# A change to a kernel

A Trainium2 kernel in raw Bass. Each change is traced through the code before it is run; then its result is given, and at the end why.

## The inputs

The reference program's inputs, by name, type and shape:

~~~text
x: float32 [16, 128, 512]
ctx_1024: float32 [16, 2048, 512]
L0_xattn_wq: float32 [512, 512]
L0_xattn_bq: float32 [512]
L0_xattn_wk: float32 [512, 512]
L0_xattn_bk: float32 [512]
L0_xattn_wv: float32 [512, 512]
L0_xattn_bv: float32 [512]
L0_xattn_wo: float32 [512, 512]
L0_xattn_bo: float32 [512]
L0_attn_in_proj_w: float32 [2048, 512]
L0_attn_conv_w: float32 [1024, 4]
L0_attn_conv_b: float32 [1024]
L0_attn_x_proj_w: float32 [64, 1024]
L0_attn_dt_proj_w: float32 [1024, 32]
L0_attn_dt_proj_b: float32 [1024]
L0_attn_A_log: float32 [1024, 16]
L0_attn_D: float32 [1024]
L0_attn_out_proj_w: float32 [512, 1024]
L0_attn_mlp_w1: float32 [2048, 512]
L0_attn_mlp_b1: float32 [2048]
L0_attn_mlp_w2: float32 [512, 2048]
L0_attn_mlp_b2: float32 [512]
L0_attn_norm1_w: float32 [512]
L0_ffn_cond: float32 [4, 2048, 256]
L0_ffn_mask: float32 [4, 2048]
L0_ffn_W_shared: float32 [512, 512]
L0_ffn_W_expert: float32 [512, 512]
L0_ffn_W_gate: float32 [512, 7]
L0_ffn_bias: float32 [512]
~~~

## The kernel

This version passes the check below. Parts that the changes do not touch are left out, as marked.

~~~python
from contextlib import ExitStack
import numpy as np
import concourse.bass as bass
from concourse import mybir
F32 = mybir.dt.float32
F32R = mybir.dt.float32r
ALU = mybir.AluOpType
ACT = mybir.ActivationFunctionType
AX = mybir.AxisListType
P = 128
LN_EPS = 1e-5
RMS_EPS = 1e-6
class Chain:
    def __init__(self, eng, sem):
        self.eng, self.sem, self.base, self.n = eng, sem, 0, 0
# ... lines 16 to 24 left out
def cross_attention(nc, x, wq_t, bq, ctx_t, wk_t, wv_t, bk, bv, bo, q_dram, attn_dram, x_dram, heads):
# ... lines 26 to 43 left out
    group = 4
    q_steps = batches // group
    T = group * queries
    assert q_steps == 4 and x.shape == (batches, queries, width)
    with ExitStack() as ctx:
        def sb(name, shape, dt=F32):
            return ctx.enter_context(nc.sbuf_tensor(name, shape, dt))
        def sem(name):
            return ctx.enter_context(nc.semaphore(name))
# ... lines 53 to 67 left out
        ident = sb("a_ident", [P, P])
# ... lines 69 to 116 left out
        def block_cols(s):
            return slice(s * block_keys, (s + 1) * block_keys)
        def head_rows(j):
            return slice(j * hd, (j + 1) * hd)
# ... lines 121 to 175 left out
        def _(pool):
            pool.memset(ident[:], 0.0).then_inc(ident_ready, 1)
# ... lines 178 to 180 left out
            pool.affine_select(out=ident[:], in_=ident[:], compare_op=ALU.not_equal, fill=1.0, base=0,
# ... lines 182 to 188 left out
            for i in range(q_steps):
# ... lines 190 to 196 left out
                pool.tensor_tensor(x_sb[i % 2], x_sb[i % 2], bo_rows.unsqueeze(1).to_broadcast([P, group, width]),
# ... lines 198 to 202 left out
        def _(act):
            act.sem_inc(v_ready, chunks)
            def high_queries(i):
                for b in range(group):
                    act.wait_ge(turned, i * group + b + 1)
                    act.copy(xn_hi[i % 2][:, :, b * P:(b + 1) * P],
                             turned_ps[:, b, :].rearrange("p (k t) -> p k t", t=P)).then_inc(xn_hi_ready, 1)
            def take_queries(i, g):
# ... lines 211 to 213 left out
                act.activation(q_out[:, :, g, :], q_ps[:, g % 2, :].rearrange("p (b t) -> p b t", t=P),
                               ACT.Identity, bias=bq_sb[:, g:g + 1]).then_inc(q_ready, 1)
# ... lines 216 to 224 left out
            def batch(i):
                for s in range(blocks):
                    n = i * blocks + s
                    for g in range(chunks):
                        act.wait_ge(proj_ready, n * 2 * chunks + g + 1)
                        act.activation(k_hi[:, g, block_cols(s)], proj[:, g % 2, :], ACT.Identity,
                                       bias=bk_sb[:, g:g + 1]).then_inc(k_hi_ready, 1)
                    for r in range(per_block):
# ... lines 233 to 237 left out
                        act.copy(v_sb[:, s * per_block + r, :], value_bank(s, r)).then_inc(v_ready, 1)
                for t in range(tiles):
# ... lines 240 to 246 left out
                    if t == 0:
                        act.wait_ge(proj_ready, (i + 1) * blocks * 2 * chunks)
                        act.copy(v_sb[:, tiles - 1, :], value_bank(blocks - 1, per_block - 1)).then_inc(v_ready, 1)
# ... lines 250 to 252 left out
        def _(dve):
# ... lines 254 to 257 left out
            dve.tensor_copy(ident_r[:], ident[:])
# ... lines 259 to 267 left out
            def normalise(i):
# ... lines 269 to 280 left out
                for b in range(group):
                    ins = dve.tensor_scalar(xn[:, b, :], x_sb[i % 2][:, b, :], moments[:, b, 0:1],
                                            rstd[:, b:b + 1], ALU.subtract, ALU.mult)
                ins.then_inc(xn_ready, 1)
            def low_queries(i):
                for b in range(group):
                    cols = slice(b * P, (b + 1) * P)
# ... lines 288 to 322 left out
            def divide(i, g):
                n = i * chunks + g
                qs = slice(g * queries, (g + 1) * queries)
# ... lines 326 to 331 left out
                dve.tensor_tensor(out_sb[:, g, :], o_acc[:, qs], out_sb[:, g, :], ALU.mult).then_inc(normalised, 1)
                dve.wait_ge(normalised, n + 1)
                dve.tensor_tensor(out_sb[:, g, :], out_sb[:, g, :], bv_sb[:, g:g + 1].to_broadcast([P, queries]),
# ... lines 335 to 377 left out
        def _(pe):
            pe.sem_inc(pv_done, 2)
            pe.wait_ge(ident_ready, 6)
            def turn_queries(i):
                pe.wait_ge(xn_ready, i + 1)
                for b in range(group):
                    if i > 0:
                        pe.wait_ge(xn_lo_ready, (i - 1) * group + b + 1)
                    for k in range(chunks):
                        ins = pe.transpose(turned_ps[:, b, k * P:(k + 1) * P], xn[:, b, k * P:(k + 1) * P],
                                           ident[:])
                    ins.then_inc(turned, 1)
            def project_queries(i, g):
                if i * chunks + g >= 2:
                    pe.wait_ge(q_ready, i * chunks + g - 1)
                cols = slice(g * P, (g + 1) * P)
# ... lines 394 to 424 left out
            def project_k(i, s, g, first):
# ... lines 426 to 435 left out
                gs = slice(g * P, (g + 1) * P)
# ... lines 437 to 440 left out
            def project_v(i, s, r, part=None):
# ... lines 442 to 450 left out
                rs = slice(r * P, (r + 1) * P)
# ... lines 452 to 468 left out
            def turn_neg_max(i):
                pe.wait_ge(pad_ready, i + 1)
                for g in range(chunks):
                    ins = pe.transpose(misc[:, g * P:(g + 1) * P],
                                       neg_max_pad[:, g * row_tiles:(g + 1) * row_tiles, :].rearrange(
                                           "p j d -> p (j d)"), ident[:])
                ins.then_inc(pad_turned, 1)
            def score_tile(i, t):
                ts = slice(t * P, (t + 1) * P)
# ... lines 478 to 485 left out
                for j in range(row_tiles):
                    pe.matmul(banks[j], ident_r[head_rows(j), j * hd:j * hd + 1].to_broadcast([hd, P]),
# ... lines 488 to 497 left out
            def values(i, t):
# ... lines 499 to 501 left out
                for g in range(chunks):
                    for j in range(row_tiles):
                        h = g * row_tiles + j
                        ins = pe.matmul(o_acc[head_rows(j), g * queries:(g + 1) * queries],
# ... lines 506 to 508 left out
                                        skip_group_check=True, tile_position=(0, j * hd))
# ... lines 510 to 554 left out
def mamba(nc, x, attn_dram, wo_t, w_in_t, conv_w, conv_b, w_x_t, w_dt_t, dt_b, a_log, d_skip,
          w_out_t, norm_w, x1_dram, zm_dram):
    batches, seq, width = x.shape
    inner = w_out_t.shape[0]
    taps = conv_w.shape[2]
    rank = w_dt_t.shape[0]
    states = a_log.shape[2]
    chunks, inner_chunks = width // P, inner // P
    group = 2
    steps = batches // group
    T = group * seq
    pairs = inner_chunks // 2
    SG = 2
    groups = states // SG
    units = groups * pairs
    rows = rank + 2 * states
    half = inner_chunks // 2
    LAST_PAIR_AT = units - groups
    assert seq == P and inner_chunks == 2 * chunks == 8 and rows == 64 and pairs == 4 and taps == 4
    assert steps % 2 == 0 and rank % 32 == 0
    PE_HEADS, PE_OUT_LAST, PE_TURN, PE_IN_X, PE_X, PE_DT = (0, 3), 1, 7, (9, 10, 11, 13), 19, (21, 23)
    PE_IN_Z, PE_OUT = (14, 15, 16, 17, 20, 22, 24, 25), (27, 29, 31)
    POOL_DT_U1, POOL_DT_H1, POOL_DT_U2, POOL_DT_U3, POOL_RSTD, POOL_OUT = 0, 2, 4, 5, 7, 9
    POOL_LOW = (28, 31)
    POOL_DT_H0 = 30
# ... lines 580 to 586 stand in the diff
        def sb(name, shape, dt=F32):
            return ctx.enter_context(nc.sbuf_tensor(name, shape, dt))
        def psum(name, shape):
            return ctx.enter_context(nc.psum_tensor(name, shape, F32))
        def sem(name):
            return ctx.enter_context(nc.semaphore(name))
        wo = sb("b_wo", [P, chunks, width])
        w_in = sb("b_w_in", [P, chunks, 2 * inner])
        w_x = sb("b_w_x", [P, inner_chunks, rows])
        w_dt = sb("b_w_dt", [rank + 1, inner])
        w_out = sb("b_w_out", [P, inner_chunks, width])
        norm_sb = sb("b_norm", [P, width])
        conv_w_sb, conv_b_sb = sb("b_conv_w", [P, inner_chunks, taps]), sb("b_conv_b", [P, inner_chunks])
# ... lines 600 to 605 stand in the diff
        xn_t = sb("b_xn_t", [P, chunks, T])
        u = sb("b_u", [P, 2, inner_chunks, T])
        gate = sb("b_gate", [P, 2, inner_chunks, T])
        bc_rows = sb("b_bc_rows", [rows, T])
        dt_low = sb("b_dt_low", [rank + 1, T])
        dt = sb("b_dt", [P, 2, inner_chunks, T])
        dt_u = sb("b_dt_u", [P, inner_chunks, T])
        bc = sb("b_bc", [P, groups, 2, SG, T])
        mix = sb("b_mix", [P, group, width])
        spare = sb("b_spare", [P, group * width])
        zeros = sb("b_zeros", [P, SG * 2 * group])
        drive = sb("b_drive", [P, 4, SG, 2, T])
        stats, moments = sb("b_stats", [P, group, 6]), sb("b_moments", [P, group, 2])
        eps_ln, eps_rms = sb("b_eps_ln", [P, group]), sb("b_eps_rms", [P, group])
        minus_half = sb("b_minus_half", [P, group])
        wait_taker = sb("b_wait_taker", [P, 1])
        shift_ln, pool_wait_taker = sb("b_shift_ln", [P, group]), sb("b_pool_wait_taker", [P, 1])
        rstd, out_rstd, mean_sq = sb("b_rstd", [P, group]), sb("b_out_rstd", [P, group]), sb("b_mean_sq", [P, group])
        e_neg = (x1[:].rearrange("p b d -> p (b d)"), mix[:].rearrange("p b d -> p (b d)"))
        e_round = (attn[:].rearrange("p b g t -> p (b g t)"), spare[:])
        squares = spare[:, 0:width]
        decay = psum("b_decay", [P, 2, SG * 2 * T])
        y_ps = psum("b_y", [P, 512])
        work = psum("b_work", [P, 3, 512])
        ready = sem("b_ready")
        a_ready, diag_ready = sem("b_a_ready"), sem("b_diag_ready")
        wo_loaded, loaded = sem("b_wo_loaded"), sem("b_loaded")
        x_half_loaded, z_half_loaded = sem("b_x_half_loaded"), sem("b_z_half_loaded")
        attn_loaded, x_loaded = sem("b_attn_loaded"), sem("b_x_loaded")
        o_ready, x1_ready, x1_stored = sem("b_o_ready"), sem("b_x1_ready"), sem("b_x1_stored")
# ... lines 636 to 641 stand in the diff
        bc_loaded = [sem(f"b_bc_loaded_{g}") for g in range(groups)]
        dt_product, t_taken = sem("b_dt_product"), sem("b_t_taken")
        abs_ready, exp_ready, rounded = sem("b_abs_ready"), sem("b_exp_ready"), sem("b_rounded")
        low_ready, log_ready, log_added = sem("b_low_ready"), sem("b_log_ready"), sem("b_log_added")
        dt_ready, dt_u_ready = sem("b_dt_ready"), sem("b_dt_u_ready")
        decay_ready = sem("b_decay_ready")
        drive_ready = sem("b_drive_ready")
        scanned = sem("b_scanned")
        y_part = sem("b_y_part")
        summed = sem("b_summed")
        y_ready = sem("b_y_ready")
        out_ready, sum_ready = sem("b_out_ready"), sem("b_sum_ready")
        squared, weighted, zm_ready, zm_stored = (sem("b_squared"), sem("b_weighted"), sem("b_zm_ready"),
                                                  sem("b_zm_stored"))
        moments_ready, rstd_ready, out_rstd_ready = sem("b_moments_ready"), sem("b_rstd_ready"), sem("b_out_rstd")
        shift_ready = sem("b_shift_ready")
        dve_order = sem("b_dve_order")
        block = ctx.enter_context(nc.Block())
        attn_v = attn_dram.rearrange("(s b) p g t -> s p b g t", b=group)
        x_v, x1_v, zm_v = (t.rearrange("(s b) t d -> s t b d", b=group) for t in (x, x1_dram, zm_dram))
        def by_batch(tokens):
            return tokens.rearrange("p (b t) -> p b t", t=seq)
        def dt_half(par, h):
            return dt[:, par, h * half:(h + 1) * half, :].rearrange("p c t -> p (c t)")
        def x_bank(n):
            return n % 3
# ... lines 668 to 678 left out
        def _(sp):
# ... lines 680 to 684 left out
            for part in range(2):
                cols = slice(part * inner, (part + 1) * inner)
                sp.dma_start(w_in[:, :, cols], w_in_v[:, :, cols]).then_inc((x_half_loaded, z_half_loaded)[part], 16)
                if part == 0:
                    sp.dma_start(conv_w_sb[:], conv_w).then_inc(x_half_loaded, 16)
                    sp.dma_start(conv_b_sb[:], conv_b).then_inc(x_half_loaded, 16)
# ... lines 691 to 740 left out
        X_HALF_LOADED, Z_HALF_LOADED, LOADED = 3 * 16, 16, 7 * 16
        @block.gpsimd
        def _(pool):
            pool.memset(ident[:], 0.0).then_inc(ready, 1)
            pool.wait_ge(ready, 1)
            pool.affine_select(out=ident[:], in_=ident[:], compare_op=ALU.not_equal, fill=1.0, base=0,
# ... lines 747 to 758 left out
            def norm_rstd(j):
# ... lines 760 to 762 left out
                pool.tensor_tensor(shift_ln[:], moments[:, :, 0], rstd[:], ALU.mult).then_inc(shift_ready, 1)
                pool.wait_ge(shift_ready, j * 2 + 1)
                pool.tensor_tensor(shift_ln[:], zeros[:, 0:group], shift_ln[:], ALU.subtract).then_inc(shift_ready, 1)
            def weigh_out(t):
                pool.wait_ge(squared, (t + 1) * group)
                make_rstd(t, out_rstd, mean_sq[:], eps_rms, out_rstd_ready)
                pool.tensor_tensor(mix[:], mix[:], norm_sb[:].unsqueeze(1).to_broadcast([P, group, width]),
                                   ALU.mult).then_inc(weighted, 1)
            def rounding_error(j, h):
                pool.wait_ge(exp_ready, j * 2 + h + 1)
                pool.tensor_tensor(pool_wait_taker[:], zeros[:, 0:1], zeros[:, 0:1], ALU.add)
                pool.tensor_scalar(e_round[h], e_neg[h], 1.0, -1.0, ALU.add, ALU.add).then_inc(rounded, 1)
                pool.wait_ge(rounded, j * 2 + h + 1)
                pool.tensor_tensor(e_neg[h], e_neg[h], e_round[h], ALU.subtract).then_inc(low_ready, 1)
            def make_dt(j, par, h):
                pool.wait_ge(log_ready, j * 2 + h + 1)
                pool.tensor_tensor(dt_half(par, h), dt_half(par, h), e_round[h], ALU.add).then_inc(log_added, 1)
                pool.wait_ge(log_added, j * 2 + h + 1)
                pool.tensor_tensor(dt_half(par, h), dt_half(par, h), e_neg[h], ALU.add).then_inc(dt_ready, 1)
            def make_dt_u(j, par, p):
                pool.wait_ge(dt_ready, j * 2 + p // 2 + 1)
                pool.wait_ge(u_ready, j + 1)
                pair = slice(2 * p, 2 * p + 2)
                pool.tensor_tensor(dt_u[:, pair, :], dt[:, par, pair, :], u[:, par, pair, :],
# ... lines 787 to 792 stand in the diff
                                   ALU.mult).then_inc(diag_ready, 1)
            def body(i, par, first, last):
                j = i + 1
                for m in range(units):
                    p, g = m // groups, m % groups
                    if g == 0:
                        pool.wait_ge(dt_u_ready, i * pairs + p + 1)
                    if p == 0:
                        pool.wait_ge(bc_loaded[g], i * 32 + 32)
                    pool.wait_ge(summed, i * units + m + 1)
                    pool.tensor_tensor(
                        drive[:, m % 4], dt_u[:, 2 * p:2 * p + 2, :].unsqueeze(1).to_broadcast([P, SG, 2, T]),
                        bc[:, g, 0].unsqueeze(2).to_broadcast([P, SG, 2, T]), ALU.mult
                    ).then_inc(drive_ready, 1)
                    if m == POOL_DT_U1:
                        make_dt_u(i, par, 1)
                    if m == POOL_DT_H1:
                        make_dt(i, par, 1)
                    if m == POOL_DT_U2:
                        make_dt_u(i, par, 2)
                    if m == POOL_DT_U3:
                        make_dt_u(i, par, 3)
# ... lines 815 to 826 left out
        def _(act):
# ... lines 828 to 833 left out
                    act.wait_ge(squared, t * group + b + 1)
            def scale_out(t):
                act.wait_ge(weighted, t + 1)
                for b in range(group):
                    ins = act.activation(mix[:, b, :], mix[:, b, :], ACT.Copy, scale=out_rstd[:, b:b + 1])
                ins.then_inc(zm_ready, 1)
            def layernorm(j, par):
                act.wait_ge(shift_ready, j * 2 + 2)
                for b in range(group):
                    ins = act.activation(xn[:, par, b, :], x1[:, b, :], ACT.Identity, bias=shift_ln[:, b:b + 1],
                                         scale=rstd[:, b:b + 1])
                ins.then_inc(xn_ready, 1)
            def take_turned(j):
                for b in range(group):
                    act.wait_ge(turned, j * group + b + 1)
                    act.copy(xn_t[:, :, b * P:(b + 1) * P],
                             work[:, b, :].rearrange("p (k t) -> p k t", t=P)).then_inc(xn_t_ready, 1)
            def tap(j, par, n):
                act.wait_ge(x_product, j * pairs + n + 1)
                for cc in range(2):
                    c = 2 * n + cc
# ... lines 855 to 865 stand in the diff
                act.copy(gate[:, par, 2 * n:2 * n + 2, :],
                         work[:, z_bank(n), :].rearrange("p (c t) -> p c t", t=T)).then_inc(z_taken, 1)
            def silu_gate(j, par):
                act.wait_ge(z_taken, (j + 1) * pairs)
                act.activation(gate[:, par], gate[:, par], ACT.Silu).then_inc(gate_ready, 1)
            def take_dbc(j, first):
                act.wait_ge(dbc_product, j + 1)
                if not first:
                    act.wait_ge(bc_stored, j * 16)
                act.copy(dt_low[0:rank, :], work[0:rank, 0, 0:T])
                act.copy(bc_rows[rank:rows, :], work[rank:rows, 0, 0:T]).then_inc(dbc_ready, 1)
            def take_t(j, par, h):
                act.wait_ge(dt_product, j * 2 + h + 1)
                if h == 0:
                    act.wait_ge(x1_stored, (j + 1) * 16)
                else:
                    act.wait_ge(zm_stored, (j + 1) * 16)
                both = work[:, 0:2, :].rearrange("p r c -> p (r c)")
                act.activation(e_neg[h], both, ACT.Abs).then_inc(abs_ready, 1)
                act.activation(dt_half(par, h), both, ACT.Relu).then_inc(t_taken, 1)
            def exp_of_abs(j, h):
                act.wait_ge(abs_ready, j * 2 + h + 1)
                act.activation(e_neg[h], e_neg[h], ACT.Exp, scale=-1.0).then_inc(exp_ready, 1)
            def log(j, h):
                act.wait_ge(low_ready, j * 2 + h + 1)
                act.activation(e_round[h], e_round[h], ACT.Ln, bias=1.0).then_inc(log_ready, 1)
            def front(j, par):
# ... lines 893 to 900 stand in the diff
                take_z(j, par, 0)
                take_dbc(j, True)
                take_t(j, par, 0)
                exp_of_abs(j, 0)
                take_t(j, par, 1)
                exp_of_abs(j, 1)
                log(j, 0)
                act.wait_ge(a_ready, 2)
            def body(i, par, first, last):
                j = i + 1
                for m in range(units):
                    p, g = m // groups, m % groups
                    act.wait_ge(y_part, i * units + m + 1)
                    if m % (units // 2) == 0:
                        act.wait_ge(dt_ready, i * 2 + p // 2 + 1)
                    slot = decay[:, m % 2].rearrange("p (q t) -> p q t", t=seq)
                    act.copy(slot[:, :, 0], zeros[:])
                    for s in range(SG):
                        for cc in range(2):
                            c, q = 2 * p + cc, (s * 2 + cc) * group
                            ins = act.activation(slot[:, q:q + group, 1:], by_batch(dt[:, par, c, :])[:, :, 1:], ACT.Exp,
                                                 scale=a_neg[:, c, g * SG + s:g * SG + s + 1])
                    ins.then_inc(decay_ready, 1)
                    if m == ACT_LOG1:
                        log(i, 1)
                    if first:
                        if m in ACT_FIRST_Z:
                            take_z(i, par, 1 + ACT_FIRST_Z.index(m))
                        if m == ACT_FIRST_GATE:
                            silu_gate(i, par)
                    else:
                        if m == ACT_SQUARES:
                            take_squares(i - 1)
                        if m == ACT_SCALE:
                            scale_out(i - 1)
                    if last:
                        continue
                    if m == ACT_XN:
# ... lines 939 to 946 stand in the diff
                        take_dbc(j, False)
                    if m in ACT_ABS:
                        take_t(j, 1 - par, ACT_ABS.index(m))
                    if m in ACT_EXP:
                        exp_of_abs(j, ACT_EXP.index(m))
                    if m == ACT_LOG0:
                        log(j, 0)
                    if m in ACT_Z:
                        take_z(j, 1 - par, ACT_Z.index(m))
                    if m == ACT_GATE:
                        silu_gate(j, 1 - par)
            def finish():
# ... lines 959 to 965 stand in the diff
            dve.sem_inc(y_part, 2)
            dve.sem_inc(y_ready, 1)
            dve.wait_ge(ready, 7)
            def add_heads(j, b, bank):
                if b == 0:
                    dve.wait_ge(x_loaded, j * 16 + 16)
                dve.wait_ge(o_ready, j * group + b + 1)
                dve.tensor_tensor(x1[:, b, :], work[:, bank, :], x1[:, b, :], ALU.add).then_inc(x1_ready, 1)
                dve.wait_ge(x1_ready, j * group + b + 1)
                chain(dve.bn_stats(stats[:, b, :], x1[:, b, :]))
                dve.memset(wait_taker[:], 0.0)
                dve.bn_aggr(moments[:, b, :], stats[:, b, :]).then_inc(moments_ready, 1)
            def convolve(j, par, n):
                dve.wait_ge(tap_ready, j * pairs + n + 1)
                for shift in range(1, taps):
                    for cc in range(2):
                        c = 2 * n + cc
                        out = by_batch(u[:, par, c, :])[:, :, shift:]
                        src = by_batch(work[:, x_bank(n), cc * T:(cc + 1) * T])[:, :, 0:seq - shift]
                        ins = dve.scalar_tensor_tensor(out, src, conv_w_sb[:, c, taps - 1 - shift:taps - shift], out,
                                                       ALU.mult, ALU.add)
                    if shift < taps - 1:
                        chain(ins)
                ins.then_inc(x_taken, 1)
            def rounding_error(j, h):
                dve.wait_ge(exp_ready, j * 2 + h + 1)
                dve.tensor_scalar(e_round[h], e_neg[h], 1.0, -1.0, ALU.add, ALU.add).then_inc(rounded, 1)
                dve.wait_ge(rounded, j * 2 + h + 1)
                dve.tensor_tensor(e_neg[h], e_neg[h], e_round[h], ALU.subtract).then_inc(low_ready, 1)
            def first_dt(j, par):
                dve.wait_ge(log_ready, j * 2 + 1)
                dve.tensor_tensor(dt_half(par, 0), dt_half(par, 0), e_round[0], ALU.add).then_inc(log_added, 1)
                dve.wait_ge(log_added, j * 2 + 1)
                dve.tensor_tensor(dt_half(par, 0), dt_half(par, 0), e_neg[0], ALU.add).then_inc(dt_ready, 1)
                dve.wait_ge(dt_ready, j * 2 + 1)
                dve.wait_ge(u_ready, j + 1)
                dve.tensor_tensor(dt_u[:, 0:2, :], dt[:, par, 0:2, :], u[:, par, 0:2, :], ALU.mult
                                  ).then_inc(dt_u_ready, 1)
            def end_pair(i, par, p):
                dve.wait_ge(summed, i * units + (p + 1) * groups + 4)
                dve.wait_ge(gate_ready, i + 1)
                pair = slice(2 * p, 2 * p + 2)
                dve.tensor_tensor(gate[:, par, pair, :], y_ps[:].rearrange("p (c t) -> p c t", t=T),
                                  gate[:, par, pair, :], ALU.mult).then_inc(y_ready, 1)
            def add_input(t, par, last):
                dve.wait_ge(zm_stored, t * 16 + 32)
                dve.wait_ge(xn_ready, t + 1)
                if not last:
                    dve.wait_ge(dt_ready, t * 2 + 4)
                for b in range(group):
                    dve.wait_ge(out_ready, t * group + b + 1)
                    dve.tensor_tensor(mix[:, b, :], work[:, b, :], xn[:, par, b, :], ALU.add).then_inc(sum_ready, 1)
            def front(j, par):
                chain.base, chain.n = 0, 0
# ... lines 1020 to 1026 stand in the diff
                for h in range(2):
                    rounding_error(j, h)
                first_dt(j, par)
                assert chain.n == FRONT_LINKS
            def body(i, par, first, last):
                j = i + 1
                chain.base, chain.n = (i + 1) * FRONT_LINKS, 0
                for m in range(units):
                    p, g = m // groups, m % groups
                    dve.wait_ge(decay_ready, i * units + m + 1)
                    dve.wait_ge(drive_ready, i * units + m + 1)
                    dve.tensor_tensor_scan(decay[:, m % 2], decay[:, m % 2],
                                           drive[:, m % 4].rearrange("p n c t -> p (n c t)"),
                                           0.0, ALU.mult, ALU.add).then_inc(scanned, 1)
                    if g == 0:
                        if p > 0:
                            end_pair(i, par, p - 1)
                        elif not first:
                            end_pair(i - 1, 1 - par, pairs - 1)
                    dve.wait_ge(scanned, i * units + m + 1)
                    if p == 0:
                        dve.wait_ge(bc_loaded[g], i * 32 + 32)
                    dve.tensor_tensor(drive[:, m % 4],
                                      decay[:, m % 2].rearrange("p (n c t) -> p n c t", c=2, t=T),
                                      bc[:, g, 1].unsqueeze(2).to_broadcast([P, SG, 2, T]),
                                      ALU.mult).then_inc(y_part, 1)
                    if not first and m == DVE_SUM:
# ... lines 1054 to 1056 left out
                    if m in DVE_X1:
                        add_heads(j, DVE_X1.index(m), 2)
                    if m in DVE_CONV:
                        convolve(j, 1 - par, DVE_CONV.index(m))
                if not last:
                    assert chain.n == FRONT_LINKS, chain.n
            def finish():
                end_pair(steps - 1, 1, pairs - 1)
# ... lines 1065 to 1067 left out
        def _(pe):
# ... lines 1069 to 1071 left out
            def project_heads(j, b, first):
                if b == 0:
                    pe.wait_ge(attn_loaded, j * 16 + 16)
                    if not first:
                        pe.wait_ge(z_taken, j * pairs)
                elif not first:
                    pe.wait_ge(x1_ready, j * group + 1)
                for g in range(chunks):
                    ins = pe.matmul(work[:, 2 - b if first else 2, :], attn[:, b, g, :], wo[:, g, :], start=(g == 0),
                                    stop=(g == chunks - 1))
                ins.then_inc(o_ready, 1)
            def turn(j, par):
                pe.wait_ge(xn_ready, j + 1)
                for b in range(group):
                    for k in range(chunks):
                        ins = pe.transpose(work[:, b, k * P:(k + 1) * P], xn[:, par, b, k * P:(k + 1) * P], ident[:])
                    ins.then_inc(turned, 1)
            def project_in(bank, cc, col):
                for k in range(chunks):
                    ins = pe.matmul(work[:, bank, cc * T:(cc + 1) * T], w_in[:, k, col:col + P],
                                    xn_t[:, k, :], start=(k == 0), stop=(k == chunks - 1))
                return ins
            def project_in_x(j, n):
# ... lines 1095 to 1108 stand in the diff
                if cc == 1:
                    ins.then_inc(z_product, 1)
            def project_x(j, par):
                pe.wait_ge(u_ready, j + 1)
                for c in range(inner_chunks):
                    ins = pe.matmul(work[0:rows, 0, 0:T], w_x[:, c], u[:, par, c, :],
                                    start=(c == 0), stop=(c == inner_chunks - 1))
                ins.then_inc(dbc_product, 1)
            def project_dt(j, h):
                if h == 0:
                    pe.wait_ge(dbc_ready, j + 1)
                    pe.wait_ge(z_taken, j * pairs + 1)
                else:
                    pe.wait_ge(t_taken, j * 2 + 1)
                for c in range(half):
                    col = (h * half + c) * P
                    ins = pe.matmul(work[:, c // 2, (c % 2) * T:(c % 2 + 1) * T], w_dt[:, col:col + P],
                                    dt_low[:], start=True, stop=True)
                ins.then_inc(dt_product, 1)
            def project_out(i, par, p, last):
                pe.wait_ge(y_ready, i * pairs + p + 2)
                if p == 0:
                    pe.wait_ge(t_taken, (i + (1 if last else 2)) * 2)
                for b in range(group):
                    for c in (2 * p, 2 * p + 1):
                        ins = pe.matmul(work[:, b, :], gate[:, par, c, b * P:(b + 1) * P], w_out[:, c, :],
                                        start=(c == 0), stop=(c == inner_chunks - 1))
                    if p == pairs - 1:
                        ins.then_inc(out_ready, 1)
            def front(j, par):
                for b in range(group):
                    project_heads(j, b, True)
                turn(j, par)
# ... lines 1142 to 1147 stand in the diff
                pe.wait_ge(loaded, LOADED)
                project_x(j, par)
                for h in range(2):
                    project_dt(j, h)
                for n in range(1, pairs):
                    for cc in range(2):
                        project_in_z(j, n, cc)
                pe.wait_ge(diag_ready, 1)
            def body(i, par, first, last):
                j = i + 1
                for m in range(units):
                    p, g = m // groups, m % groups
                    if g == 0:
                        pe.wait_ge(y_ready, i * pairs + p + 1)
                        for cc in range(2):
                            c = 2 * p + cc
                            pe.matmul(y_ps[:, cc * T:(cc + 1) * T], d_diag[:, c], u[:, par, c, :],
                                      start=(cc == 0), stop=False, skip_group_check=True)
                    pe.wait_ge(y_part, i * units + m + 1 + 2)
                    for s in range(SG):
                        ins = pe.matmul(y_ps[:], ident[:], drive[:, m % 4, s].rearrange("p c t -> p (c t)"),
                                        start=False, stop=(g == groups - 1 and s == SG - 1), skip_group_check=True)
                    ins.then_inc(summed, 1)
                    if not first and m == PE_OUT_LAST:
                        project_out(i - 1, 1 - par, pairs - 1, False)
                    if not last:
                        if m in PE_HEADS:
                            project_heads(j, PE_HEADS.index(m), False)
                        if m == PE_TURN:
# ... lines 1177 to 1182 stand in the diff
                            project_dt(j, PE_DT.index(m))
                        if m in PE_IN_Z:
                            project_in_z(j, PE_IN_Z.index(m) // 2, PE_IN_Z.index(m) % 2)
                    if m in PE_OUT:
                        project_out(i, par, PE_OUT.index(m), last)
            def finish():
                project_out(steps - 1, 1, pairs - 1, True)
            run_steps(pe, front, body, finish)
def feed_forward(nc, x1_dram, zm_dram, w1_t, b1, w2_t, b2, norm_w, w_gate, w_shared_t, w_expert_t, bias, out):
    batches, _, width = x1_dram.shape
    hidden = w2_t.shape[0]
    gates = w_gate.shape[1]
    chunks, hidden_chunks = width // P, hidden // P
    group = 2
    steps = batches // group
    T = group * P
    LOWEST = -3.4e38
    LAG = 3
    piece = 2
    pieces = hidden_chunks // piece
    assert gates == 7 and steps % 2 == 0
# ... lines 1204 to 1206 left out
    with ExitStack() as ctx:
        def sb(name, shape, dt=F32):
            return ctx.enter_context(nc.sbuf_tensor(name, shape, dt))
        def psum(name, shape):
            return ctx.enter_context(nc.psum_tensor(name, shape, F32))
        def sem(name):
            return ctx.enter_context(nc.semaphore(name))
# ... lines 1214 to 1219 left out
        ident = sb("c_ident", [P, P])
# ... lines 1221 to 1272 left out
        def _(sp):
# ... lines 1274 to 1277 left out
            for n in range(pieces):
# ... lines 1279 to 1285 left out
                if n == 1:
                    for dst, src in ((b1_sb[:], b1), (b2_sb[:], b2.partition_broadcast(P)),
                                     (norm_sb[:], norm_w.partition_broadcast(P)),
                                     (bias_sb[:], bias.partition_broadcast(P))):
# ... lines 1290 to 1314 left out
        def _(pool):
            pool.memset(ident[:], 0.0).then_inc(ready, 1)
# ... lines 1317 to 1321 left out
            pool.affine_select(out=ident[:], in_=ident[:], compare_op=ALU.not_equal, fill=1.0, base=0,
                               pattern=[[-1, P]], channel_multiplier=1).then_inc(ready, 1)
            for n in range(pieces):
                rows = slice(n * piece, (n + 1) * piece)
# ... lines 1326 to 1332 left out
            def body(t, par, first, last):
                pool.wait_ge(consts_loaded, CONSTS_LOADED)
                pool.wait_ge(zm_turned, (t + 1) * group)
                pool.tensor_tensor(zm[:, par], zm[:, par], b2_sb[:].unsqueeze(1).to_broadcast([P, group, width]),
# ... lines 1337 to 1343 left out
        def _(act):
            act.sem_inc(h_ready, 2)
            def take_zm(i):
                for b in range(group):
                    act.wait_ge(zm_turned, i * group + b + 1)
                    act.copy(zm_hi[:, :, b * P:(b + 1) * P],
# ... lines 1350 to 1356 left out
            def take_xf(t):
                for b in range(group):
                    act.wait_ge(xf_turned, t * group + b + 1)
                    act.copy(xf_t[:, :, b * P:(b + 1) * P],
                             turned_ps[:, b, :].rearrange("p (k t) -> p k t", t=P)).then_inc(xf_t_ready, 1)
            def exponentials(t):
                act.wait_ge(logits_ready, t + 1)
                for b in range(group):
                    ins = act.activation(exps[:, b, :], top[:, b, :], ACT.Exp, bias=neg_top[:, b:b + 1],
# ... lines 1366 to 1369 left out
            def body(i, par, first, last):
                for m in range(hidden_chunks):
                    act.wait_ge(h_product, i * hidden_chunks + m + 1)
                    act.wait_ge(h_lo_ready, i * hidden_chunks + m + 1)
                    act.activation(h[:, m % 4, :], ring[:, m % 2, 0:T], ACT.Gelu,
                                   bias=b1_sb[:, m:m + 1]).then_inc(h_ready, 1)
# ... lines 1376 to 1390 left out
        def _(dve):
# ... lines 1392 to 1397 left out
            def split_weights(n):
                cols, rows = slice(n * piece * P, (n + 1) * piece * P), slice(n * piece, (n + 1) * piece)
# ... lines 1400 to 1406 left out
            def split_zm(i):
                for b in range(group):
                    cols = slice(b * P, (b + 1) * P)
# ... lines 1410 to 1426 left out
            def make_x2(t):
                dve.wait_ge(rms_ready, t * 2 + 2)
                for b in range(group):
                    ins = dve.scalar_tensor_tensor(mix[:, b, :], mix[:, b, :], rms_rstd[:, b:b + 1], norm_sb[:],
                                                   ALU.mult, ALU.mult)
# ... lines 1432 to 1442 left out
            def make_xf(t):
                dve.wait_ge(rstd_ready, t * 2 + 2)
                dve.wait_ge(out_stored, t * 16 + 16)
                for b in range(group):
                    ins = dve.tensor_scalar(xf[:, b, :], mix[:, b, :], moments[:, b, 0:1], rstd[:, b:b + 1],
                                            ALU.subtract, ALU.mult)
                ins.then_inc(xf_ready, 1)
                dve.wait_ge(xf_ready, t + 1)
                chain(dve.tensor_tensor(mix[:], mix[:], bias_sb[:].unsqueeze(1).to_broadcast([P, group, width]),
                                        ALU.add))
            def take_gate(t):
# ... lines 1454 to 1462 left out
                dve.tensor_scalar(neg_top[:], top[:, :, 0], -1.0, None, ALU.mult).then_inc(logits_ready, 1)
            def weigh(t):
                dve.wait_ge(exp_ready, t + 1)
                chain(dve.reciprocal(exp_sum[:], exp_sum[:]))
                chain(dve.tensor_tensor(two[:], exps[:, :, 0:2], exp_sum[:].unsqueeze(2).to_broadcast([P, group, 2]),
                                        ALU.mult))
                chain(dve.tensor_reduce(two_sum[:], two[:], AX.X, ALU.add))
                chain(dve.reciprocal(two_sum[:], two_sum[:]))
                chain(dve.tensor_tensor(two[:], two[:], two_sum[:].unsqueeze(2).to_broadcast([P, group, 2]), ALU.mult))
                chain(dve.tensor_reduce(token_weight[:], two[:], AX.X, ALU.add))
            def finish(t, b):
                dve.wait_ge(ffn_ready, t * group + b + 1)
                chain(dve.scalar_tensor_tensor(out_sb[:, b, :], experts_ps[:, 1, :], token_weight[:, b:b + 1],
                                               mix[:, b, :], ALU.mult, ALU.add))
# ... lines 1477 to 1516 left out
        def _(pe):
            pe.sem_inc(h_used, 4)
            pe.wait_ge(ready, 6)
            def turn_zm(i, par, waits):
# ... lines 1521 to 1523 left out
                for b in range(group):
                    for k in range(chunks):
                        ins = pe.transpose(turned_ps[:, b, k * P:(k + 1) * P], zm[:, par, b, k * P:(k + 1) * P],
                                           ident[:])
                    ins.then_inc(zm_turned, 1)
            def first_product(i, m, first):
# ... lines 1530 to 1534 left out
                cols = slice(m * P, (m + 1) * P)
# ... lines 1536 to 1540 left out
            def second_product(i, m, first):
# ... lines 1542 to 1546 left out
                for b in range(group):
                    rows = slice(b * P, (b + 1) * P)
# ... lines 1549 to 1552 left out
            def turn_xf(t):
                pe.wait_ge(xf_ready, t + 1)
                for b in range(group):
                    for k in range(chunks):
                        ins = pe.transpose(turned_ps[:, b, k * P:(k + 1) * P], xf[:, b, k * P:(k + 1) * P], ident[:])
# ... lines 1558 to 1600 left out
def perceiver_layer(nc, i, out):
    batches, seq, width = i["x"].shape
    heads_shape = (batches, P, width // P, seq)
    q_dram = nc.dram_tensor("q_scratch", heads_shape, F32).ap()
    x_dram = nc.dram_tensor("x_scratch", (batches, seq, width), F32).ap()
    attn_dram = nc.dram_tensor("attn_scratch", heads_shape, F32).ap()
    x1_dram = nc.dram_tensor("x1_scratch", (batches, seq, width), F32).ap()
    zm_dram = nc.dram_tensor("zm_scratch", (batches, seq, width), F32).ap()
# ... lines 1609 to 1613 left out
    feed_forward(nc, x1_dram, zm_dram, i["mlp_w1"], i["mlp_b1"], i["mlp_w2"], i["mlp_b2"], i["norm1_w"],
                 i["W_gate"], i["W_shared"], i["W_expert"], i["bias"], out)
def kernel(**inputs):
# ... lines 1617 to 1622 left out
    laid_out = {
# ... lines 1624 to 1634 left out
        "W_gate": a["W_gate"], "W_shared": a["W_shared"].T, "W_expert": a["W_expert"].T, "bias": a["bias"],
# ... lines 1636 to 1645 left out
~~~

## The check

Each version is built for the chip and then run in the instruction-level simulator with its race detector on. The run must end, and the outputs must be finite and agree with the reference within bounds. A version can fail by a data race, a semaphore race, a deadlock, NaN or inf, wrong values, a read of memory that it has not written, or a refusal by the build. The simulator fills memory that was never written with NaN and refuses most reads of bytes that still belong to an earlier tile.

## Change 1, to the kernel above

~~~diff
--- before.py
+++ after.py
@@ -580,7 +580,9 @@
     ACT_LOG1, ACT_SQUARES, ACT_XN, ACT_XN_T, ACT_SCALE, ACT_TAP, ACT_U = 1, 7, 8, 10, 11, (12, 13, 15, 17), 18
     ACT_Z, ACT_DBC, ACT_ABS, ACT_EXP, ACT_LOG0, ACT_GATE = (19, 20, 25, 29), 22, (24, 26), (25, 27), 28, 30
     ACT_FIRST_Z, ACT_FIRST_GATE = (0, 1, 2), 3
-    DVE_SUM, DVE_X1, DVE_CONV = 4, (3, 5), (12, 13, 14, 16)
+    DVE_SUM, DVE_X1, DVE_CONV = 4, (3, 5), (12, 13, 14)
+    PE_CONV = 17
+    taken = pairs - 1
     LATE_GROUPS = 3
     bc_dram = nc.dram_tensor("bc_scratch", (steps, 2 * states, T), F32).ap()
     with ExitStack() as ctx:
@@ -600,6 +602,7 @@
         a_neg, d_sb = sb("b_a", [P, inner_chunks, states]), sb("b_d", [P, inner_chunks])
         ident = sb("b_ident", [P, P])
         d_diag = sb("b_d_diag", [P, inner_chunks, P])
+        tap_diag = sb("b_tap_diag", [P, 2, taps, P])
         attn = sb("b_attn", [P, group, chunks, P])
         x1 = sb("b_x1", [P, group, width])
         xn = sb("b_xn", [P, 2, group, width])
@@ -636,6 +639,7 @@
         xn_ready, turned, xn_t_ready = sem("b_xn_ready"), sem("b_turned_ready"), sem("b_xn_t_ready")
         x_product, tap_ready, x_taken = sem("b_x_product"), sem("b_tap_ready"), sem("b_x_taken")
         z_product, z_taken = sem("b_z_product"), sem("b_z_taken")
+        x_copied, tap_diag_ready, convolved = sem("b_x_copied"), sem("b_tap_diag_ready"), sem("b_convolved")
         u_ready, gate_ready = sem("b_u_ready"), sem("b_gate_ready")
         dbc_product, dbc_ready = sem("b_dbc_product"), sem("b_dbc_ready")
         bc_stored = sem("b_bc_stored")
@@ -787,6 +791,10 @@
                                    ALU.mult).then_inc(dt_u_ready, 1)
             def front(j, par):
                 norm_rstd(j)
+                pool.wait_ge(x_half_loaded, X_HALF_LOADED)
+                pool.tensor_tensor(tap_diag[:], ident[:].unsqueeze(1).unsqueeze(1).to_broadcast([P, 2, taps, P]),
+                                   conv_w_sb[:, 2 * taken:, :].unsqueeze(3).to_broadcast([P, 2, taps, P]),
+                                   ALU.mult).then_inc(tap_diag_ready, 1)
                 pool.wait_ge(loaded, LOADED)
                 pool.tensor_tensor(d_diag[:], ident[:].unsqueeze(1).to_broadcast([P, inner_chunks, P]),
                                    d_sb[:].unsqueeze(2).to_broadcast([P, inner_chunks, P]),
@@ -855,11 +863,20 @@
                     ins = act.activation(u[:, par, c, :], work[:, x_bank(n), cc * T:(cc + 1) * T], ACT.Identity,
                                          bias=conv_b_sb[:, c:c + 1], scale=conv_w_sb[:, c, taps - 1:taps])
                 ins.then_inc(tap_ready, 1)
+            def copy_last(j, par):
+                act.wait_ge(x_product, (j + 1) * pairs)
+                act.copy(u[:, par, 2 * taken:, :],
+                         work[:, x_bank(taken), :].rearrange("p (c t) -> p c t", t=T)).then_inc(x_copied, 1)
             def silu_u(j, par):
                 for h in range(2):
-                    act.wait_ge(x_taken, j * pairs + (h + 1) * (pairs // 2))
-                    hc = slice(h * half, (h + 1) * half)
-                    ins = act.activation(u[:, par, hc, :], u[:, par, hc, :], ACT.Silu)
+                    act.wait_ge(x_taken, j * taken + (2, taken)[h])
+                    hc = slice(h * half, min((h + 1) * half, 2 * taken))
+                    act.activation(u[:, par, hc, :], u[:, par, hc, :], ACT.Silu)
+                act.wait_ge(convolved, j + 1)
+                for cc in range(2):
+                    c = 2 * taken + cc
+                    ins = act.activation(u[:, par, c, :], work[:, x_bank(taken), cc * T:(cc + 1) * T], ACT.Silu,
+                                         bias=conv_b_sb[:, c:c + 1])
                 ins.then_inc(u_ready, 1)
             def take_z(j, par, n):
                 act.wait_ge(z_product, j * pairs + n + 1)
@@ -893,8 +910,9 @@
                 layernorm(j, par)
                 take_turned(j)
                 act.wait_ge(x_half_loaded, X_HALF_LOADED)
-                for n in range(pairs):
+                for n in range(taken):
                     tap(j, par, n)
+                copy_last(j, par)
                 act.wait_ge(loaded, LOADED)
                 act.activation(a_neg[:], a_neg[:], ACT.Exp).then_inc(a_ready, 1)
                 silu_u(j, par)
@@ -939,8 +957,10 @@
                         layernorm(j, 1 - par)
                     if m == ACT_XN_T:
                         take_turned(j)
-                    if m in ACT_TAP:
+                    if m in ACT_TAP[:taken]:
                         tap(j, 1 - par, ACT_TAP.index(m))
+                    if m == ACT_TAP[taken]:
+                        copy_last(j, 1 - par)
                     if m == ACT_U:
                         silu_u(j, 1 - par)
                     if m == ACT_DBC:
@@ -959,7 +979,7 @@
                 take_squares(steps - 1)
                 scale_out(steps - 1)
             run_steps(act, front, body, finish)
-        FRONT_LINKS = group + pairs * (taps - 2)
+        FRONT_LINKS = group + taken * (taps - 2)
         @block.vector
         def _(dve):
             chain = Chain(dve, dve_order)
@@ -1020,7 +1040,7 @@
                 for b in range(group):
                     add_heads(j, b, 2 - b)
                 dve.wait_ge(x_half_loaded, X_HALF_LOADED)
-                for n in range(pairs):
+                for n in range(taken):
                     convolve(j, par, n)
                 dve.wait_ge(a_ready, 1)
                 dve.tensor_scalar(a_neg[:], a_neg[:], -1.0, None, ALU.mult).then_inc(a_ready, 1)
@@ -1095,14 +1115,23 @@
                 if n == 0:
                     pe.wait_ge(xn_t_ready, (j + 1) * group)
                 if n == 3:
-                    pe.wait_ge(x_taken, j * pairs + 1)
+                    pe.wait_ge(x_taken, j * taken + 1)
                 for cc in range(2):
                     ins = project_in(x_bank(n), cc, (2 * n + cc) * P)
                 ins.then_inc(x_product, 1)
+            def convolve_last(j, par):
+                pe.wait_ge(x_copied, j + 1)
+                for cc in range(2):
+                    out = by_batch(work[:, x_bank(taken), cc * T:(cc + 1) * T])
+                    x_in = by_batch(u[:, par, 2 * taken + cc, :])
+                    for shift in range(taps):
+                        ins = pe.matmul(out[:, :, shift:], tap_diag[:, cc, taps - 1 - shift], x_in[:, :, 0:seq - shift],
+                                        start=(shift == 0), stop=(shift == taps - 1), skip_group_check=True)
+                ins.then_inc(convolved, 1)
             def project_in_z(j, n, cc):
                 if cc == 0:
                     if n < 2:
-                        pe.wait_ge(x_taken, j * pairs + n + 2)
+                        pe.wait_ge(x_taken, j * taken + n + 2)
                     else:
                         pe.wait_ge(z_taken, j * pairs + n)
                 ins = project_in(z_bank(n), cc, inner + (2 * n + cc) * P)
@@ -1142,6 +1171,8 @@
                 pe.wait_ge(x_half_loaded, X_HALF_LOADED)
                 for n in range(pairs):
                     project_in_x(j, n)
+                pe.wait_ge(tap_diag_ready, 1)
+                convolve_last(j, par)
                 pe.wait_ge(z_half_loaded, Z_HALF_LOADED)
                 for cc in range(2):
                     project_in_z(j, 0, cc)
@@ -1177,6 +1208,8 @@
                             turn(j, 1 - par)
                         if m in PE_IN_X:
                             project_in_x(j, PE_IN_X.index(m))
+                        if m == PE_CONV:
+                            convolve_last(j, 1 - par)
                         if m == PE_X:
                             project_x(j, 1 - par)
                         if m in PE_DT:
~~~

### Trace

1. The hunks in order.
 - Constants: `DVE_CONV` loses its fourth entry, `PE_CONV = 17`, `taken = pairs - 1` = 3.
 - SBUF: new `tap_diag` [P, 2, taps, P].
 - Semaphores: new `x_copied`, `tap_diag_ready`, `convolved`.
 - Pool `front`: builds `tap_diag` from `ident` and `conv_w_sb`.
 - ACT: new `copy_last` (reads `work` bank 0, writes `u` chunks 6 and 7). `silu_u` counts `x_taken` by 3 and reads bank 0 for the last pair.
 - ACT `front` and `body`: three taps, then `copy_last`.
 - DVE: `FRONT_LINKS` uses `taken`, and `front` runs three convolves.
 - PE: `x_taken` waits use `j * taken`; new `convolve_last` into bank 0, called in `front` and at m = 17.

2. Does SBUF still hold everything? From the asserts and `attn` (4 chunks), width is 512 and inner 1024. `rows == 64` with `rank % 32 == 0` gives rank 32 and 16 states; T = 256 and groups = 8.
 - `wo` 8192, `w_in` 32768, `w_x` 2048, `w_dt` 4096, `w_out` 16384, norm 2048, conv 160: 65696.
 - `a_neg` and `d_sb` 544, `ident` 512, `d_diag` 4096, `attn` 4096, `x1` 4096, `xn` 8192, `xn_t` 4096: 91328.
 - `u` 16384, `gate` 16384, `bc_rows` and `dt_low` 2048, `dt` 16384, `dt_u` 8192, `bc` 32768, `mix` 4096, `spare` 4096: 191680.
 - `zeros` 32, `drive` 16384, small ones 128: 208224.
 
 With `tap_diag` at 2*4*128*4 = 4096 the total is 212320. The Trainium skill's SBUF page gives about 208 KiB usable, about 212,800 bytes. That leaves about 500 bytes, about 250 if small tensors round up to 32. It is tight, but it fits on the printed figures. PSUM is unchanged: 4 + 1 + 3 = 8 banks.

3. Is `tap_diag` written from ready data? `pool.wait_ge(x_half_loaded, X_HALF_LOADED)` waits for 48, which is all three DMAs on that semaphore, `conv_w_sb` included. `ident` was finished earlier on Pool; DVE starts behind `dve.wait_ge(ready, 7)` and produces `moments_ready`. The waits inside `norm_rstd` are left out. Both operands are SBUF, legal for Pool, and shapes broadcast to [P, 2, 4, P]. PE waits `tap_diag_ready` 1 before its first use.

4. Does `convolve_last` accumulate properly? For cc = 0, shift 0 has `start=True` over both batches' 128 columns, so all 256 columns get their bits set. Shifts 1, 2 and 3 add on columns `shift:`. For cc = 1 the start clears the whole bank's bits, but cc = 0 is already complete and data stays. The weight index `taps - 1 - shift` matches the DVE form. The bias is applied once, in `silu_u`, while `copy_last` copies raw products. The arithmetic closes.

5. Who owns bank 0 meanwhile? `project_in_x` n = 3 writes it after `x_taken` reaches j*3 + 1, the end of convolve 0. `copy_last` waits `x_product` (j+1)*4, and that semaphore still rises four times a step. PE rewrites after `x_copied` j+1. ACT reads after `convolved` j+1, and `project_x` writes after `u_ready`. Each handover has its wait.

6. `x_taken` readers: it rises 3 per step. `silu_u` asks j*3 + 2 and j*3 + 3; `project_in_z` n = 0, 1 asks j*3 + 2 and j*3 + 3. For j = 0 that is 2, 3; for j = 1 it is 5, 6. All are reachable. `chain.n` in a step is 2 + 3*2 = 8, equal to `FRONT_LINKS`.

7. Does PE at m = 17 wait on ACT in a circle? PE needs `x_copied`, made by ACT at m = 17. That ACT pass needs `y_part` only through DVE unit 15. ACT at m = 18 waits `convolved`, which needs DVE unit 17, whose decay ACT has already issued. No cycle arises from the new pair alone.

8. `tap_ready` remains. Its incrementer is `ins.then_inc(tap_ready, 1)` in `tap`, once per n. `tap` is now called for n = 0, 1, 2 in `front` and for `m in ACT_TAP[:taken]`, m = 12, 13, 15, in `body`. `copy_last` increments `x_copied` instead. So `tap_ready` rises by 3 per step. Its reader is `dve.wait_ge(tap_ready, j * pairs + n + 1)` in `convolve`, which no hunk touches. Do the two counts agree?
 - j = 0: waits 1, 2, 3; available 3. Good.
 - j = 1, n = 0 (DVE m = 12): wait 5. Taps 0 and 1 of step 1 make 4 and 5; satisfied after ACT m = 13.
 - j = 1, n = 1 (m = 13): wait 6, satisfied after ACT m = 15, which needs `y_part` 16 = 2 + 14, through DVE unit 13, issued before this convolve. Reachable.
 - j = 1, n = 2 (m = 14): wait 7. All taps through step 1 make 6. The seventh is tap 0 of j = 2.

9. Can ACT reach tap 0 of j = 2 while DVE stands at m = 14 of i = 0? DVE has issued units 0 to 14, so `y_part` is 2 + 15 = 17. ACT at m = 16 asks 17 and passes. At m = 17 it asks 18, which only DVE unit 15 gives. ACT stops there, before `copy_last`. PE at m = 15 asks `y_part` 18 and stops too. Pool soon runs out of `summed`. The tap for j = 2 lies a whole body ahead, so nothing can raise `tap_ready` to 7. `steps` is even, hence at least 2, so body i = 0 does run with j = 1 unless it is last, and `q_steps == 4` with a group of 4 gives 16 batches, 8 steps.

10. Weighing: the space total is narrow but fits. The new PSUM and `u` accesses are ordered, and the mismatched waits in `convolve` are stricter than needed, so they open no race earlier. The forecast is a hang in the first body: DVE waits for `tap_ready` 7 with only 6 ever produced, on every schedule.

Verdict before the run: it deadlocks (chance of passing: 3 in 100).

### Result

The version deadlocked.

~~~text
DeadlockException: Deadlock detected!
simulate(): machine quiescent with 63 timeline(s) still parked — deadlock:
  core 0 I-11010: parked on SemWait { wait: SyncWait { sync_type: semaphore, id: 196, ant_name: Some("b_y_part"), wait_mode: sem_ge_imm, wait_value: Some(18), wait_reg: None }, receive_overhead_ns: 29 }
  core 0 I-7347: parked on SemWait { wait: SyncWait { sync_type: semaphore, id: 173, ant_name: Some("b_dbc_ready"), wait_mode: sem_ge_imm, wait_value: Some(2), wait_reg: None }, receive_overhead_ns: 0 }
  core 0 I-7761: parked on SemWait { wait: SyncWait { sync_type: semaphore, id: 197, ant_name: Some("b_summed"), wait_mode: sem_ge_imm, wait_value: Some(20), wait_reg: None }, receive_overhead_ns: 35 }
[cut]
~~~

## Trying a fix

Step 8 found it: `tap_ready` rises three per step, `convolve` still counts four. The parked `b_y_part` 18 fits ACT at m = 17 or PE at m = 15, and `b_summed` 20 Pool at m = 19. The list is cut before any `tap_ready` wait. `convolve` must count by `taken`.

~~~diff
--- before.py
+++ after.py
@@ -997,5 +997,5 @@
                 dve.bn_aggr(moments[:, b, :], stats[:, b, :]).then_inc(moments_ready, 1)
             def convolve(j, par, n):
-                dve.wait_ge(tap_ready, j * pairs + n + 1)
+                dve.wait_ge(tap_ready, j * taken + n + 1)
                 for shift in range(1, taps):
                     for cc in range(2):
~~~

For j = 1 the waits become 4, 5 and 6, made by ACT at m = 12, 13 and 15; the last needs only DVE unit 13, before the convolve at m = 14. Each wait again names its own tap, since ACT raises the count in order. The build already accepted the space. The new risk is what the hang hid: `copy_last` and `convolve_last` in the body, whose handovers and unit numbers close on recount, and left-out lines reading these counts. Chance of passing: 90 in 100.

The patched version passed the check.

The run confirms the new stride for `convolve`, and the copies, diagonal products and handovers pass with it in the simulator; the patched version was not run on a chip. The patch cures the fault, adds no order beyond tap n of the same step, and gives up nothing. Besides `y_part`, that last tap also waits for `x_product`, raised for n = 2 by PE at m = 11; PE asks there for `y_part` 14, so no DVE unit later than 13 is needed.

## Why change 1 failed

The rule that decides the case comes from the code: a wait must be reachable by its increments. Where it stands for the n-th event of step j, its per-step stride must equal the amount raised per step: a larger stride asks for increments of a later step, as here, and a smaller one can let the wait pass before its own event. Before the change `tap` ran `pairs` times a step and the wait counted by `pairs`. A chip would hang too, since no schedule raises `tap_ready` to 7; the Trainium skill's page on debugging hangs lists an unsatisfiable semaphore wait as a cause.

The trace in hindsight. The forecast was right, and steps 8 and 9 decided it.

Step 3 rested on the left-out body of `norm_rstd`, and step 5 did not examine `z_bank`, whose definition is left out. The failing run leaves both unsettled beyond its stop. That the patched version, with only the wait changed, passes supports steps 2 to 7 in the build and simulator: space, accumulation and the new handovers. It settles nothing about the chip.

To carry over. When a change alters how often per step a semaphore is raised, list every wait on that semaphore and recompute its per-step stride, including waits in functions the diff leaves alone. Test the second step, because at j = 0 the old and new strides agree.
